# A change to a kernel

A Trainium2 kernel in Tile. Each change is traced through the code before it is run; then its result is given, and at the end why.

## The inputs

From the reference program:

~~~python
kernel_name = 'mk_gps_d1_gnn_r8_d37a01'
~~~

The reference program's inputs, by name, type and shape:

~~~text
x: float32 [6250, 256]
src: int32 [100000]
dst: int32 [100000]
L0_gnn_W_w: float32 [256, 256]
L0_gnn_W_b: float32 [256]
L0_gnn_a_w: float32 [512]
L0_gnn_a_b: float32 [1]
L0_mix_Wq: float32 [256, 256]
L0_mix_Wkv: float32 [512, 256]
L0_mix_Wproj: float32 [256, 256]
L0_mix_bproj: float32 [256]
L0_ffn_router_w: float32 [8, 256]
L0_ffn_w1: float32 [8, 256, 256]
L0_ffn_b1: float32 [8, 256]
L0_ffn_w2: float32 [8, 256, 256]
L0_ffn_b2: float32 [8, 256]
~~~

## The kernel

This version passes the check below. Parts that the changes do not touch are left out, as marked.

~~~python
import struct
from contextlib import ExitStack
import concourse.bass as bass
import concourse.tile as tile
from concourse import mybir
from concourse.masks import make_identity
from concourse._compat import with_exitstack
F32 = mybir.dt.float32
F16 = mybir.dt.float16
BF16 = mybir.dt.bfloat16
I32 = mybir.dt.int32
I16 = mybir.dt.int16
# ... lines 13 to 15 left out
AX = mybir.AxisListType
PSUM = bass.MemoryType.PSUM
DRAM = bass.MemoryType.DRAM
P = 128
N = 6250
D = 256
E = 100000
H = 8
NX = 8
NT = (N + P - 1) // P
NP = NT * P
CH = 17
CAP = CH * P
SLOTS = P * 1024
KB = 0x3C000000
PADSRC = 7000
# ... lines 32 to 42 stand in the diff
    nc = tc.nc
    V, S, G, T, SP = nc.vector, nc.scalar, nc.gpsimd, nc.tensor, nc.sync
    cpool = ctx.enter_context(tc.tile_pool(name="const", bufs=1))
    dpool = ctx.enter_context(tc.tile_pool(name="dram", bufs=1, space=DRAM))
    def const(shape, dt, name):
        return cpool.tile(shape, dt, name=name, tag=name)
# ... lines 49 to 54 stand in the diff
    ident16 = const([P, P], F16, "ident16")
    V.tensor_copy(ident16, ident)
    ones = const([P, P], F32, "ones")
    V.memset(ones, 1.0)
    ones16 = const([P, P], F16, "ones16")
    V.memset(ones16, 1.0)
    mhalf = const([P, GR], F32, "mhalf")
    V.memset(mhalf, -0.5)
    iota_sc = const([P, P, CH], F16, "iota_sc")
    G.iota(iota_sc, pattern=[[1, P], [0, CH]], base=0, channel_multiplier=0,
           allow_small_or_imprecise_dtypes=True)
    nid = const([P, NT], F32, "nid")
    G.iota(nid, pattern=[[P, NT]], base=0, channel_multiplier=1,
           allow_small_or_imprecise_dtypes=True)
    frd = const([P, NT, 2], F32, "frd")
    frm = const([P, NT, 4], BF16, "frm")
    st_i = const([1, NT + 1], I32, "st_i")
    shift = const([P, 1], F32, "shift")
    w1h = const([P, 2, NX, D], F16, "w1h")
    w1l = const([P, 2, NX, D], F16, "w1l")
    w2h = const([P, 2, NX, D], F16, "w2h")
    w2l = const([P, 2, NX, D], F16, "w2l")
    rwh = const([P, 2, NX], F16, "rwh")
    rwl = const([P, 2, NX], F16, "rwl")
    b1t = const([P, 2, NX], F32, "b1t")
    b2s = const([P, GR, D], F16, "b2s")
    c3s = [const([P, GR, 4, NX], F16, f"c3_{i}") for i in range(2)]
    def split(hi, lo, v):
# ... lines 83 to 167 stand in the diff
                SP.dma_start(out=xt[:, :n, :],
                             in_=x[full[0] * P:(full[0] + n) * P, :].rearrange("(n p) d -> p n d", p=P))
# ... lines 170 to 325 stand in the diff
            G.iota(ip, pattern=[[0, 1]], base=0, channel_multiplier=1)
            for c in range(7):
                V.tensor_scalar(sgi[:, c:c + 1], ip, c, 3, op0=ALU.logical_shift_right, op1=ALU.bitwise_and)
            V.tensor_scalar(sgi[:, 7:8], ip, 1, None, op0=ALU.bitwise_and)
            V.tensor_copy(sg[:, 0:8], sgi)
            V.tensor_scalar(sg[:, 0:7], sg[:, 0:7], -1.5, None, op0=ALU.add)
            V.tensor_tensor(sg[:, 0:7], sg[:, 0:7], sg[:, 0:7], op=ALU.mult)
            V.tensor_scalar(sg[:, 0:7], sg[:, 0:7], 1.0, None, op0=ALU.is_gt)
            V.tensor_scalar(sg[:, 0:7], sg[:, 0:7], 2.0, -1.0, op0=ALU.mult, op1=ALU.add)
            V.tensor_scalar(sg[:, 8:9], sg[:, 7:8], -2.0, 1.0, op0=ALU.mult, op1=ALU.add)
# ... lines 336 to 362 stand in the diff
                    neg(cur.rearrange("p (g s) -> p g s", s=4 * b)[:, :, b:3 * b])
                elif k == 10:
                    neg(cur[:, :512], sg[:, 8:9])
                    neg(cur[:, 512:], sg[:, 9:10])
                else:
# ... lines 368 to 387 stand in the diff
            V.tensor_scalar(s32, cur.bitcast(I32), 13, 0x1FFF, op0=ALU.logical_shift_right, op1=ALU.bitwise_and)
# ... lines 389 to 423 stand in the diff
    nid_e = const([P, NX], F32, "nid_e")
    G.iota(nid_e, pattern=[[1, NX]], base=0, channel_multiplier=0, allow_small_or_imprecise_dtypes=True)
    def row(v):
        return v.unsqueeze(1).to_broadcast([P, P, CH])
    A = {}
    M = {}
    def keys(t):
        a = A[t] = {}
        reg = SP.value_load(st_i[0:1, t:t + 1], min_val=0, max_val=E)
        key = mp.tile([P, CH], I32, name="key", bufs=3)
        SP.dma_start(out=key, in_=keys_d[bass.ds(reg, CAP)].rearrange("(p c) -> p c", p=P))
        a["srow"] = mp.tile([P, CAP], I16, name="srow", bufs=3)
        SP.dma_start(out=a["srow"], in_=srcs_d[bass.ds(reg, CAP)].partition_broadcast(P))
        a["key"] = key
    def rest(t):
        a = A[t]
        a["x2"] = mp.tile([P, D], F32, name="x2", bufs=4)
        SP.dma_start(out=a["x2"], in_=x2p_d[t // GR][(t % GR) * P:(t % GR + 1) * P, :])
    def index(t):
        a = A[t]
        a["di"] = mp.tile([P, CH], I32, name="di", bufs=3)
        V.tensor_scalar(a["di"], a["key"], 0x1FFF, None, op0=ALU.bitwise_and)
        si = mp.tile([P, CH], I32, name="si", bufs=2)
        V.tensor_scalar(si, a["key"], 13, 0x1FFF, op0=ALU.logical_shift_right, op1=ALU.bitwise_and)
        a["sl"] = mp.tile([P, CH], F16, name="sl", bufs=4)
        V.tensor_scalar(a["sl"], si, float(-t * P), None, op0=ALU.add)
    def gather(t):
        a = A[t]
        a["g32"] = gp.tile([P, CH, RF], F32, name="gt")
        a["gt"] = a["g32"].bitcast(F16)
        a["fd"] = a["g32"][:, :, P + 1]
        for c in range(CH):
            if c == 5 and ok(t - 3):
                power(t - 3)
            G.indirect_dma_start(out=a["g32"][:, c, :], out_offset=None, in_=table[:, :],
                                 in_offset=bass.IndirectOffsetOnAxis(ap=a["di"][:, c:c + 1], axis=0))
    def power(t):
        a = A[t]
        G.tensor_tensor(a["rs"], a["rs"], mhalf[:, 0:1], op=ALU.pow)
    def one_hot(t):
# ... lines 464 to 467 left out
        a["st"] = mp.tile([P, CAP], BF16, name="st")
        V.tensor_scalar(a["st"], a["srow"], nid[:, t:t + 1], None, op0=ALU.is_equal)
        tick()
    def seg_max(t):
        a = A[t]
        fp = mp.tile([P, CH], F16, name="fp")
        V.tensor_scalar(fp, a["fd"], shift, None, op0=ALU.add)
        tick()
        mm = mp.tile([P, P, CH], F16, name="mm", bufs=1)
        V.tensor_tensor(mm, a["oh"], row(fp), op=ALU.mult)
# ... lines 478 to 514 left out
        V.scalar_tensor_tensor(z, z, 0.2, z, op0=ALU.mult, op1=ALU.max)
# ... lines 516 to 519 left out
    def weight(t):
        a = A[t]
        wh = mp.tile([P, CH], F16, name="wh")
# ... lines 523 to 543 left out
    def head(t):
# ... lines 545 to 550 left out
        a["mv"] = mp.tile([P, 2], F32, name="mv2")
        bst = mp.tile([P, 6], F32, name="bst2")
        x2 = a["x2"]
# ... lines 554 to 565 left out
    def norm(t):
# ... lines 567 to 573 left out
        x2, rs = a["x2"], a["rs"]
        nm = mp.tile([P, 1], F32, name="nm2")
        r1 = mp.tile([P, 1], F32, name="r12")
        V.scalar_tensor_tensor(nm, a["mv"][:, 0:1], -1.0, rs, op0=ALU.mult, op1=ALU.mult)
        yield
        V.tensor_scalar(r1, rs, 1.0, None, op0=ALU.add)
        yield
        tt = mp.tile([P, D], F32, name="tt")
        cat = mp.tile([P, 2, D], F16, name="cat2")
        S.activation(cat[:, 0, :], x2, AF.Identity, scale=rs, bias=nm)
        S.activation(tt, x2, AF.Identity, scale=rs, bias=nm)
# ... lines 585 to 590 left out
        SP.dma_start(out=m["tT"][:, :, i * P:(i + 1) * P], in_=cat.rearrange("p a d -> p (a d)"), transpose=True)
# ... lines 592 to 598 left out
        for kc in range(2):
# ... lines 600 to 623 left out
    def combine(b):
# ... lines 625 to 653 left out
        c3 = m["c3"] = c3s[b % 2]
# ... lines 655 to 666 left out
    def bias2(b):
        m = M[b]
        n = m["n"]
        for i in range(0, n, 2):
            k = min(2, n - i)
            pb = ps1.tile([P, 2, D], F32, name="pb", tag="py", bufs=3)
# ... lines 673 to 676 left out
    def ffn1(u, fs):
        w = u["w"]
        for f in fs:
# ... lines 680 to 695 left out
            u["hs"].append((h32, h16))
    def split_h(u, f):
        w = u["w"]
        h32, h16 = u["hs"][f]
        l16 = mp.tile([P, GR * P], F16, name="l16", bufs=4)
        V.tensor_tensor(l16[:, :w], h32[:, :w], h16[:, :w], op=ALU.subtract)
        tick()
        u["ls"].append(l16)
    def ffn2(u, lo, hi):
        hs, ls = u["hs"], u["ls"]
        for b, e, i, o in u["rows"][lo:hi]:
            m = M[b]
            c = slice(o, o + P)
            py = ps1.tile([P, D], F32, name="py", tag="py", bufs=3)
            k = 0
            for f in range(2):
                for h_, w in ((hs[f][1], w2h), (ls[f], w2h), (hs[f][1], w2l)):
                    T.matmul(py, h_[:, c], w[:, f, e, :], start=(k == 0), stop=(k == 5))
                    k += 1
            acc = m["acc"]
            V.scalar_tensor_tensor(acc[:, i, :], py, m["cw"][:, i, e:e + 1], acc[:, i, :], op0=ALU.mult, op1=ALU.add)
            tick()
            if e == NX - 1:
                t = BATCH[b][i]
                r = rows_of(t)
                SP.dma_start(out=out[t * P:t * P + r, :], in_=acc[:r, i, :])
    def take():
        if not units:
            return None
        u = dict(parts=[], rows=[], w=0, hs=[], ls=[])
        while units and u["w"] + M[units[0][0]]["n"] * P <= GR * P:
            b, e = units.pop(0)
            n = M[b]["n"]
            u["parts"].append((b, e, u["w"]))
            u["rows"] += [(b, e, i, u["w"] + i * P) for i in range(n)]
# ... lines 731 to 735 left out
    for n in sizes:
        t0 = sum(len(q) for q in BATCH)
        BATCH.append(list(range(t0, t0 + n)))
        for i in range(n):
            where[t0 + i] = (len(BATCH) - 1, i)
    assert sum(sizes) == NT
    units = []
    chains = []
    def tick(k=1):
        for _ in range(k):
            for c in list(chains):
                if next(c, "end") == "end":
                    chains.remove(c)
# ... lines 749 to 756 stand in the diff
        keys(2)
        index(0)
        index(1)
        gather(0)
        one_hot(0)
        pend = full = picked = ready = None
        s_ = 0
        while True:
            s_ += 1
            t = s_ - 1
            g = s_ - 2
            h = s_ - 3
            if h > NT and not units and pend is None and full is None and picked is None and ready is None:
                break
            if ok(s_ + 2):
                keys(s_ + 2)
            if ok(t):
                rest(t)
            if ok(s_):
                gather(s_)
            elif ok(h):
                power(h)
            if ready is not None:
                units += [(ready, e) for e in range(NX)]
# ... lines 781 to 783 left out
            up = pend
            if ok(s_ + 1):
                index(s_ + 1)
            if ok(g):
                aggregate(g)
            if picked is not None:
                chains.append(combine(picked))
            if full is not None:
                chains.append(choose(full))
            if ok(t):
                seg_max(t)
            if up:
                split_h(up, 0)
                split_h(up, 1)
            if ok(g):
                hd = head(g)
                next(hd)
                chains.append(hd)
            if ua:
                ffn1(ua, [0])
            if ok(t):
# ... lines 805 to 848 left out
def kernel(**inputs):
# ... lines 850 to 856 left out
    for name in _INS:
        a = _np.ascontiguousarray(inputs[name])
        arrays[f"in_{name}_dram"] = a
        args.append(nc.dram_tensor(f"in_{name}_dram", a.shape, _mybir.dt.from_np(a.dtype), kind="ExternalInput").ap())
    for i, (shape, dtype) in enumerate(_OUTS):
        dt = _mybir.dt.from_np(_np.dtype(dtype))
        args.append(nc.dram_tensor(f"out_{i}_dram", shape, dt, kind="ExternalOutput").ap())
# ... lines 864 to 868 left out
~~~

## The check

Each version is built for the chip and then run in the instruction-level simulator with its race detector on. The run must end, and the outputs must be finite and agree with the reference within bounds. A version can fail by a data race, a semaphore race, a deadlock, NaN or inf, wrong values, a read of memory that it has not written, or a refusal by the build. The simulator fills memory that was never written with NaN and refuses most reads of bytes that still belong to an earlier tile. Tile gives a tile its slot at its first write; tiles of one tag take their slots in the order in which the code first writes them, while other ready work may be reordered; a deadlock over slots is found when the kernel is built.

## Change 1, to the kernel above

~~~diff
--- before.py
+++ after.py
@@ -32,11 +32,14 @@
 RW = 516
 RF = RW // 2
 GR = 4
+SHARE, SWAP = 0.55, 2.5
 TILE_GROUPS = [list(range(g, min(g + GR, NT))) for g in range(0, NT, GR)]
 def bits_to_float(b):
     return struct.unpack("<f", struct.pack("<I", b))[0]
 def rows_of(t):
     return min(P, N - t * P)
+def ok(t):
+    return 0 <= t < NT
 @with_exitstack
 def gps_kernel(ctx: ExitStack, tc: tile.TileContext, x, src, dst, W_w, W_b, a_w, a_b,
                Wq, Wkv, Wproj, bproj, router_w, w1, b1, w2, b2, out):
@@ -49,6 +52,7 @@
     table = dpool.tile([NP, RF], F32, name="table")
     keys_d = dpool.tile([SLOTS], I32, name="keys_d")
     srcs_d = dpool.tile([SLOTS], I16, name="srcs_d")
+    q_d = [dpool.tile([len(g) * P, D], F32, name=f"q_d{i}") for i, g in enumerate(TILE_GROUPS)]
     x2p_d = [dpool.tile([len(g) * P, D], F32, name=f"x2p_d{i}") for i, g in enumerate(TILE_GROUPS)]
     ident = const([P, P], F32, "ident")
     make_identity(nc, ident)
@@ -83,85 +87,22 @@
         S.copy(hi, v)
         V.tensor_tensor(lo, v, hi, op=ALU.subtract)
     with ExitStack() as pro:
+        pro.enter_context(tc.manual_schedule())
         wp = pro.enter_context(tc.tile_pool(name="pro", bufs=1))
         rp = pro.enter_context(tc.tile_pool(name="prot", bufs=2))
-        srt_ps = pro.enter_context(tc.tile_pool(name="srtp", bufs=1, space=PSUM))
         pps = pro.enter_context(tc.tile_pool(name="pps", bufs=1, space=PSUM))
         sI = wp.tile([125, 800], I32, name="sI")
         SP.dma_start(out=sI, in_=src.rearrange("(p c) -> p c", p=125))
         dI = wp.tile([125, 800], I32, name="dI")
         S.dma_start(out=dI, in_=dst.rearrange("(p c) -> p c", p=125))
         K0 = wp.tile([P, 1024], F32, name="K0")
-        G.memset(K0, bits_to_float(KB | (PADSRC << 13)))
+        V.memset(K0, bits_to_float(KB | (PADSRC << 13)))
         V.tensor_scalar(sI, sI, 13, KB, op0=ALU.logical_shift_left, op1=ALU.bitwise_or)
         V.tensor_tensor(K0[:125, :800].bitcast(I32), sI, dI, op=ALU.bitwise_or)
-        def load_T(dst_h, dst_l, w, rows):
-            for r in range(0, rows, P):
-                wt = rp.tile([P, D], F32, name="wt", tag="xn")
-                SP.dma_start(out=wt, in_=w[r:r + P, :])
-                for kc in range(2):
-                    p = pps.tile([P, 512], F32, name="p_wt", tag="xt")
-                    T.transpose(p[:, :P], wt[:, kc * P:(kc + 1) * P], ident)
-                    if dst_l is None:
-                        S.copy(dst_h[:, kc, r:r + P], p[:, :P])
-                    else:
-                        split(dst_h[:, kc, r:r + P], dst_l[:, kc, r:r + P], p[:, :P])
-        NW = D + 2
-        weh = wp.tile([P, 2, NW], F16, name="weh")
-        wel = wp.tile([P, 2, NW], F16, name="wel")
-        we = wp.tile([P, 2, NW], F32, name="we")
-        SP.dma_start(out=we[:, :, :D], in_=W_w.rearrange("(k p) o -> p k o", p=P))
-        acol = wp.tile([P, 4], F32, name="acol")
-        with nc.allow_non_contiguous_dma(reason="a_w by column"):
-            SP.dma_start(out=acol, in_=a_w.rearrange("(j p) -> p j", p=P))
-        wwt = wp.tile([P, 2, D], F32, name="wwt")
-        load_T_tmp = wwt
-        for r in range(2):
-            for kc in range(2):
-                p = pps.tile([P, 512], F32, name="p_wt", tag="xt")
-                T.transpose(p[:, :P], we[:, r, kc * P:(kc + 1) * P], ident)
-                S.copy(load_T_tmp[:, kc, r * P:(r + 1) * P], p[:, :P])
-        for r in range(2):
-            p = pps.tile([P, 512], F32, name="p_wt", tag="xt")
-            for kc in range(2):
-                T.matmul(p[:, :2], wwt[:, kc, r * P:(r + 1) * P], acol[:, kc::2],
-                         start=(kc == 0), stop=(kc == 1))
-            S.copy(we[:, r, D:], p[:, :2])
-        split(weh, wel, we)
-        be = wp.tile([1, NW], F32, name="be")
-        SP.dma_start(out=be[:, :D], in_=W_b[None, :])
-        bcol = wp.tile([P, 2], F32, name="bcol")
-        ab = wp.tile([1, 1], F32, name="ab")
-        with nc.allow_non_contiguous_dma(reason="bias by column"):
-            SP.dma_start(out=bcol, in_=W_b.rearrange("(k p) -> p k", p=P))
-            SP.dma_start(out=ab, in_=a_b[None, :])
-        p = pps.tile([P, 512], F32, name="p_wt", tag="xt")
-        for kc in range(2):
-            T.matmul(p[0:1, :2], bcol[:, kc:kc + 1], acol[:, kc::2], start=(kc == 0), stop=(kc == 1))
-        S.copy(be[:, D:], p[0:1, :2])
-        V.tensor_tensor(be[:, D + 1:], be[:, D + 1:], ab, op=ALU.add)
-        def bias_rows(b, w, name):
-            hl = wp.tile([1, 2, w], F16, name=name + "1")
-            split(hl[:, 0, :], hl[:, 1, :], b)
-            two = wp.tile([2, w], F16, name=name)
-            SP.dma_start(out=two[0:1, :], in_=hl[:, 0, :])
-            SP.dma_start(out=two[1:2, :], in_=hl[:, 1, :])
-            return two
-        be2 = bias_rows(be, NW, "be2")
-        wkvh = wp.tile([P, 2, 2 * D], F16, name="wkvh")
-        wkvl = wp.tile([P, 2, 2 * D], F16, name="wkvl")
-        load_T(wkvh, wkvl, Wkv, 2 * D)
-        wqh = wp.tile([P, 2, D], F16, name="wqh")
-        wql = wp.tile([P, 2, D], F16, name="wql")
-        load_T(wqh, wql, Wq, D)
-        wpt = wp.tile([P, 2, D], F32, name="wpt")
-        load_T(wpt, None, Wproj, D)
-        bp = wp.tile([1, D], F32, name="bp")
-        SP.dma_start(out=bp, in_=bproj[None, :])
-        bp2 = bias_rows(bp, D, "bp2")
-        xT = wp.tile([P, 4, NP], F16, name="xT")
-        def load_x(g):
-            xt = rp.tile([P, GR, D], F32, name="xt", tag="big")
+        xts = {}
+        def load_x(gi):
+            g = TILE_GROUPS[gi]
+            xt = xts[gi] = rp.tile([P, GR, D], F32, name="xt", bufs=4)
             full = [t for t in g if rows_of(t) == P]
             if full:
                 n = len(full)
@@ -170,156 +111,357 @@
             for i, t in enumerate(g):
                 r = rows_of(t)
                 if r < P:
-                    G.memset(xt[:, i, :], 0.0)
+                    V.memset(xt[:, i, :], 0.0)
                     SP.dma_start(out=xt[:r, i, :], in_=x[t * P:t * P + r, :])
-            return xt
+        def scratch(name):
+            return pps.tile([P, 512], F32, name=name, tag="kq", bufs=2)
+        def load_T(parts, w, rows):
+            for r in range(0, rows, P):
+                wt = rp.tile([P, D], F32, name="wt")
+                SP.dma_start(out=wt, in_=w[r:r + P, :])
+                p = scratch("p_wt")
+                for kc in range(2):
+                    T.transpose(p[:, kc * P:(kc + 1) * P], wt[:, kc * P:(kc + 1) * P], ident)
+                pv = p[:, :2 * P].rearrange("p (k r) -> p k r", k=2)
+                d = parts(r)
+                if len(d) == 1:
+                    S.copy(d[0], pv)
+                else:
+                    split(d[0], d[1], pv)
+        NW = D + 2
+        weh = wp.tile([P, 2, NW], F16, name="weh")
+        wel = wp.tile([P, 2, NW], F16, name="wel")
+        kqh = wp.tile([P, 2, 2 * D], F16, name="kqh")
+        kql = wp.tile([P, 2, 2 * D], F16, name="kql")
+        wvh = wp.tile([P, 2, D], F16, name="wvh")
+        wvl = wp.tile([P, 2, D], F16, name="wvl")
+        wpt = wp.tile([P, 2, D], F32, name="wpt")
+        def bias_rows(b, w, name):
+            hl = wp.tile([1, 2, w], F16, name=name + "1")
+            split(hl[:, 0, :], hl[:, 1, :], b)
+            two = wp.tile([2, w], F16, name=name)
+            SP.dma_start(out=two[0:1, :], in_=hl[:, 0, :])
+            SP.dma_start(out=two[1:2, :], in_=hl[:, 1, :])
+            return two
+        load_x(0)
+        we = wp.tile([P, 2, NW], F32, name="we")
+        SP.dma_start(out=we[:, :, :D], in_=W_w.rearrange("(k p) o -> p k o", p=P))
+        acol = wp.tile([P, 4], F32, name="acol")
+        bcol = wp.tile([P, 2], F32, name="bcol")
+        ab = wp.tile([1, 1], F32, name="ab")
+        be = wp.tile([1, NW], F32, name="be")
+        bp = wp.tile([1, D], F32, name="bp")
+        with nc.allow_non_contiguous_dma(reason="vectors by column"):
+            SP.dma_start(out=acol, in_=a_w.rearrange("(j p) -> p j", p=P))
+            SP.dma_start(out=bcol, in_=W_b.rearrange("(k p) -> p k", p=P))
+            SP.dma_start(out=ab, in_=a_b[None, :])
+        SP.dma_start(out=be[:, :D], in_=W_b[None, :])
+        SP.dma_start(out=bp, in_=bproj[None, :])
+        load_x(1)
+        W = {}
+        def weights():
+            wwt = wp.tile([P, 2, D], F32, name="wwt")
+            for r in range(2):
+                p = scratch("p_wt")
+                for kc in range(2):
+                    T.transpose(p[:, kc * P:(kc + 1) * P], we[:, r, kc * P:(kc + 1) * P], ident)
+                S.copy(wwt[:, :, r * P:(r + 1) * P], p[:, :2 * P].rearrange("p (k r) -> p k r", k=2))
+            p = scratch("p_wt")
+            for r in range(2):
+                for kc in range(2):
+                    T.matmul(p[:, 2 * r:2 * r + 2], wwt[:, kc, r * P:(r + 1) * P], acol[:, kc::2],
+                             start=(r == 0 and kc == 0), stop=(r == 1 and kc == 1))
+            pb = scratch("p_wb")
+            for kc in range(2):
+                T.matmul(pb[0:1, :2], bcol[:, kc:kc + 1], acol[:, kc::2], start=(kc == 0), stop=(kc == 1))
+            S.copy(we[:, :, D:], p[:, 0:4].rearrange("p (r c) -> p r c", r=2))
+            S.copy(be[:, D:], pb[0:1, :2])
+            split(weh, wel, we)
+            yield .6
+            V.tensor_tensor(be[:, D + 1:], be[:, D + 1:], ab, op=ALU.add)
+            W["be2"] = bias_rows(be, NW, "be2")
+            yield .5
+            load_T(lambda r: (kqh[:, :, r:r + P], kql[:, :, r:r + P]), Wkv[0:D, :], D)
+            yield .7
+            load_T(lambda r: (kqh[:, :, D + r:D + r + P], kql[:, :, D + r:D + r + P]), Wq, D)
+            yield .7
+            load_T(lambda r: (wvh[:, :, r:r + P], wvl[:, :, r:r + P]), Wkv[D:2 * D, :], D)
+            yield .7
+            load_T(lambda r: (wpt[:, :, r:r + P],), Wproj, D)
+            W["bp2"] = bias_rows(bp, D, "bp2")
+            yield .3
         def mm3(ps, lh, w_h, w_l, last):
             k = 0
             for kc in range(2):
                 for a, b in ((lh[kc], w_h), (lh[2 + kc], w_h), (lh[kc], w_l)):
                     T.matmul(ps, a, b[:, kc, :], start=(k == 0), stop=(k == 5 and last))
                     k += 1
-        def elu_exp(ps):
-            neg_ = rp.tile([P, D], F32, name="eneg")
-            S.activation(neg_, ps, AF.Relu, scale=-1.0)
-            e_ = rp.tile([P, D], F32, name="eexp")
+        ctx_ps = pps.tile([P, 512], F32, name="ctx_ps")
+        XS, XN, XP = {}, {}, {}
+        RT = {}
+        def stats(t):
+            gi, i = divmod(t, GR)
+            if i == 0:
+                XS[gi] = [rp.tile([P, GR, 2], F32, name="bmv", bufs=3), rp.tile([P, GR], F32, name="rstd", bufs=3),
+                          rp.tile([P, GR], F32, name="nmr", bufs=3)]
+            mv, rstd, nmr = XS[gi]
+            st = rp.tile([P, 6], F32, name="bst")
+            V.bn_stats(st, xts[gi][:, i, :])
+            V.bn_aggr(mv[:, i, :], st)
+            n = len(TILE_GROUPS[gi])
+            if i == n - 1:
+                G.tensor_scalar(rstd[:, :n], mv[:, :n, 1], 1e-5, None, op0=ALU.add)
+                G.tensor_tensor(rstd[:, :n], rstd[:, :n], mhalf[:, :n], op=ALU.pow)
+                G.tensor_tensor(nmr[:, :n], mv[:, :n, 0], rstd[:, :n], op=ALU.mult)
+                G.tensor_scalar(nmr[:, :n], nmr[:, :n], -1.0, None, op0=ALU.mult)
+        def norm_x(t):
+            gi, i = divmod(t, GR)
+            mv, rstd, nmr = XS[gi]
+            xi = xts[gi][:, i, :]
+            xn = rp.tile([P, D], F32, name="xn")
+            cat = rp.tile([P, 2, D], F16, name="cat")
+            S.activation(cat[:, 0, :], xi, AF.Identity, scale=rstd[:, i:i + 1], bias=nmr[:, i:i + 1])
+            S.activation(xn, xi, AF.Identity, scale=rstd[:, i:i + 1], bias=nmr[:, i:i + 1])
+            G.tensor_tensor(cat[:, 1, :], xn, cat[:, 0, :], op=ALU.subtract)
+            xT = XN[t] = rp.tile([P, 4, P], F16, name="xT", bufs=4)
+            SP.dma_start(out=xT, in_=cat.rearrange("p a d -> p (a d)"), transpose=True)
+        def products(t):
+            lh = [XN[t][:, j, :] for j in range(4)]
+            pw = pps.tile([P, 512], F32, name="p_wh", tag="wh", bufs=2)
+            mm3(pw[:, :NW], lh, weh, wel, False)
+            T.matmul(pw[:, :NW], ones16[0:2, :], W["be2"], start=False, stop=True)
+            pk = pps.tile([P, 512], F32, name="p_kq", tag="kq", bufs=2)
+            mm3(pk, lh, kqh, kql, True)
+            pv = pps.tile([P, D], F32, name="p_v", tag="v")
+            mm3(pv, lh, wvh, wvl, True)
+            XP[t] = (pw, pk, pv)
+            del XN[t]
+        def evacuate(t):
+            gi, i = divmod(t, GR)
+            pw, pk, pv = XP.pop(t)
+            if i == 0:
+                RT[gi] = rp.tile([P, GR, RF], F32, name="rt32")
+            rt32 = RT[gi]
+            rt = rt32.bitcast(F16)
+            neg_ = rp.tile([P, 2 * D], F32, name="eneg")
+            S.activation(neg_, pk, AF.Relu, scale=-1.0)
+            v1 = rp.tile([P, D], F32, name="v1", bufs=3)
+            S.copy(v1, pv)
+            e_ = rp.tile([P, 2 * D], F32, name="eexp")
             S.activation(e_, neg_, AF.Exp, scale=-1.0)
-            return e_
-        ctx_ps = pps.tile([P, 512], F32, name="ctx_ps", tag="ctx")
-        def project(g):
-            xt = load_x(g)
+            w32 = rp.tile([P, D], F32, name="w32")
+            S.copy(rt[:, i, :D], pw[:, :D])
+            S.copy(w32, pw[:, :D])
+            S.copy(frd[:, t, :], pw[:, D:NW])
+            G.tensor_tensor(rt[:, i, D + 4:RW], w32, rt[:, i, :D], op=ALU.subtract)
+            kq = rp.tile([P, 2 * D], F32, name="kq1", bufs=3)
+            V.scalar_tensor_tensor(kq, pk, 0.0, e_, op0=ALU.max, op1=ALU.add)
+            SP.dma_start(out=q_d[gi][i * P:(i + 1) * P, :], in_=kq[:, D:])
+            XP[t] = (kq, v1)
+            g = TILE_GROUPS[gi]
             n = len(g)
-            st = rp.tile([P, GR, 6], F32, name="bst")
-            mv = rp.tile([P, GR, 2], F32, name="bmv")
-            rstd = rp.tile([P, GR], F32, name="rstd")
-            nmr = rp.tile([P, GR], F32, name="nmr")
-            for i in range(n):
-                V.bn_stats(st[:, i, :], xt[:, i, :])
-                V.bn_aggr(mv[:, i, :], st[:, i, :])
-            G.tensor_scalar(rstd[:, :n], mv[:, :n, 1], 1e-5, None, op0=ALU.add)
-            G.tensor_tensor(rstd[:, :n], rstd[:, :n], mhalf[:, :n], op=ALU.pow)
-            G.tensor_tensor(nmr[:, :n], mv[:, :n, 0], rstd[:, :n], op=ALU.mult)
-            G.tensor_scalar(nmr[:, :n], nmr[:, :n], -1.0, None, op0=ALU.mult)
-            rt32 = rp.tile([P, GR, RF], F32, name="rt32")
-            rt = rt32.bitcast(F16)
-            G.memset(rt[:, :, D:D + 2], 1.0)
-            for i, t in enumerate(g):
-                c0 = t * P
-                r = rows_of(t)
-                xn = rp.tile([P, D], F32, name="xn", tag="xn")
-                S.activation(xn, xt[:, i, :], AF.Identity, scale=rstd[:, i:i + 1], bias=nmr[:, i:i + 1])
-                cat = rp.tile([P, 2, D], F16, name="cat", tag="cat")
-                S.activation(cat[:, 0, :], xt[:, i, :], AF.Identity, scale=rstd[:, i:i + 1], bias=nmr[:, i:i + 1])
-                G.tensor_tensor(cat[:, 1, :], xn, cat[:, 0, :], op=ALU.subtract)
-                SP.dma_start(out=xT[:, :, c0:c0 + P], in_=cat.rearrange("p a d -> p (a d)"), transpose=True)
-                lh = [xT[:, j, c0:c0 + P] for j in range(4)]
-                pw = pps.tile([P, 512], F32, name="p_wh", tag="wh")
-                mm3(pw[:, :NW], lh, weh, wel, False)
-                T.matmul(pw[:, :NW], ones16[0:2, :], be2, start=False, stop=True)
-                w32 = rp.tile([P, NW], F32, name="w32")
-                S.copy(w32, pw[:, :NW])
-                S.copy(rt[:, i, :D], pw[:, :D])
-                G.tensor_tensor(rt[:, i, D + 4:RW], w32[:, :D], rt[:, i, :D], op=ALU.subtract)
-                G.tensor_copy(frd[:, t, :], w32[:, D:])
-                G.tensor_copy(rt32[:, i, P + 1:P + 2], w32[:, D:D + 1])
-                pk = pps.tile([P, 512], F32, name="p_kv", tag="kv")
-                mm3(pk, lh, wkvh, wkvl, True)
-                ek = elu_exp(pk[:, :D])
-                k1 = rp.tile([P, D], F32, name="k1", tag="k1")
-                V.scalar_tensor_tensor(k1, pk[:, :D], 0.0, ek, op0=ALU.max, op1=ALU.add)
-                v1 = rp.tile([P, D], F32, name="v1", tag="v1")
-                S.copy(v1, pk[:, D:])
-                for hh in range(2):
-                    cs = slice(hh * P, (hh + 1) * P)
-                    T.matmul(ctx_ps[:, cs], v1[:r, cs], k1[:r, cs], start=(t == 0 and hh == 0), stop=False)
-                T.matmul(ctx_ps[:, 2 * P:2 * P + D], ones[:r, :], k1[:r, :], start=False, stop=(t == NT - 1))
-            SP.dma_start(out=table[g[0] * P:(g[0] + n) * P, :].rearrange("(n p) w -> p n w", p=P),
-                         in_=rt32[:, :n, :])
-        for g in TILE_GROUPS:
-            project(g)
-        for dh, dl, w in ((w1h, w1l, w1), (w2h, w2l, w2)):
-            for e in range(0, NX, 2):
-                ws = rp.tile([P, 2, 2, D], F32, name="ws", tag="big")
+            if i == n - 1:
+                V.memset(rt[:, :, D:D + 2], 1.0)
+                V.tensor_copy(rt32[:, :n, P + 1], frd[:, g[0]:g[0] + n, 0])
+                SP.dma_start(out=table[g[0] * P:(g[0] + n) * P, :].rearrange("(n p) w -> p n w", p=P),
+                             in_=rt32[:, :n, :])
+        def context(t):
+            kq, v1 = XP.pop(t)
+            r = rows_of(t)
+            for hh in range(2):
+                cs = slice(hh * P, (hh + 1) * P)
+                T.matmul(ctx_ps[:, cs], v1[:r, cs], kq[:r, cs], start=(t == 0 and hh == 0), stop=False)
+                T.matmul(ctx_ps[:, 2 * P + hh:2 * P + hh + 1], kq[:r, cs], ones[:r, 0:1], start=False,
+                         stop=(t == NT - 1 and hh == 1))
+        def experts():
+            for dh, dl, w in ((w1h, w1l, w1), (w2h, w2l, w2)):
+                for e in range(0, NX, 2):
+                    ws = rp.tile([P, 2, 2, D], F32, name="ws")
+                    for kc in range(2):
+                        SP.dma_start(out=ws[:, kc, :, :],
+                                     in_=w[e:e + 2, kc * P:(kc + 1) * P, :].rearrange("e p f -> p e f"))
+                    yield
+                    S.copy(dh[:, :, e:e + 2, :], ws)
+                    G.tensor_tensor(dl[:, :, e:e + 2, :], ws, dh[:, :, e:e + 2, :], op=ALU.subtract)
+                    yield
+        def small_weights():
+            rws = wp.tile([NX, D], F32, name="rws")
+            SP.dma_start(out=rws, in_=router_w)
+            with nc.allow_non_contiguous_dma(reason="b1 by column"):
                 for kc in range(2):
-                    SP.dma_start(out=ws[:, kc, :, :], in_=w[e:e + 2, kc * P:(kc + 1) * P, :].rearrange("e p f -> p e f"))
-                G.tensor_copy(dh[:, :, e:e + 2, :], ws)
-                G.tensor_tensor(dl[:, :, e:e + 2, :], ws, dh[:, :, e:e + 2, :], op=ALU.subtract)
-        rws = wp.tile([NX, D], F32, name="rws")
-        SP.dma_start(out=rws, in_=router_w)
-        for kc in range(2):
-            p = pps.tile([P, 512], F32, name="p_wt", tag="xt")
-            T.transpose(p[:, :NX], rws[:, kc * P:(kc + 1) * P], ident[:NX, :NX])
-            split(rwh[:, kc, :], rwl[:, kc, :], p[:, :NX])
-        with nc.allow_non_contiguous_dma(reason="b1 by column"):
+                    SP.dma_start(out=b1t[:, kc, :], in_=b1[:, kc * P:(kc + 1) * P].rearrange("e p -> p e"))
+            b2f = wp.tile([3 * NX, D], F32, name="b2f")
+            for j in range(3):
+                SP.dma_start(out=b2f[j * NX:(j + 1) * NX, :], in_=b2)
+            V.memset(b2s, 0.0)
+            for c3 in c3s:
+                V.memset(c3, 0.0)
+            yield 0.
+            p = scratch("p_wt")
             for kc in range(2):
-                SP.dma_start(out=b1t[:, kc, :], in_=b1[:, kc * P:(kc + 1) * P].rearrange("e p -> p e"))
-        b2f = wp.tile([3 * NX, D], F32, name="b2f")
-        for j in range(3):
-            SP.dma_start(out=b2f[j * NX:(j + 1) * NX, :], in_=b2)
-        b2h = wp.tile([3 * NX, D], F16, name="b2h")
-        S.copy(b2h, b2f)
-        b2l = wp.tile([3 * NX, D], F16, name="b2l")
-        V.tensor_tensor(b2l, b2f, b2h, op=ALU.subtract)
-        G.memset(b2s, 0.0)
-        for c3 in c3s:
-            G.memset(c3, 0.0)
-        for i in range(GR):
-            SP.dma_start(out=b2s[32 * i:32 * i + 2 * NX, i, :], in_=b2h[0:2 * NX, :])
-            SP.dma_start(out=b2s[32 * i + 2 * NX:32 * i + 3 * NX, i, :], in_=b2l[2 * NX:, :])
+                T.transpose(p[:, kc * NX:(kc + 1) * NX], rws[:, kc * P:(kc + 1) * P], ident[:NX, :NX])
+            split(rwh, rwl, p[:, :2 * NX].rearrange("p (k e) -> p k e", k=2))
+            b2h = wp.tile([3 * NX, D], F16, name="b2h")
+            S.copy(b2h, b2f)
+            b2l = wp.tile([3 * NX, D], F16, name="b2l")
+            V.tensor_tensor(b2l, b2f, b2h, op=ALU.subtract)
+            for i in range(GR):
+                SP.dma_start(out=b2s[32 * i:32 * i + 2 * NX, i, :], in_=b2h[0:2 * NX, :])
+                SP.dma_start(out=b2s[32 * i + 2 * NX:32 * i + 3 * NX, i, :], in_=b2l[2 * NX:, :])
+            yield .5
         ksum = wp.tile([P, D], F32, name="ksum")
-        S.copy(ksum, ctx_ps[:, 2 * P:])
-        rks = wp.tile([P, D], F32, name="rks")
-        V.tensor_scalar(rks, ksum, 1e-30, None, op0=ALU.max)
-        V.reciprocal(rks, rks)
-        ctxT = wp.tile([P, 2, P], F32, name="ctxT")
-        G.memset(ctxT, 0.0)
-        for hh in range(2):
-            for j in range(4):
-                b = slice(j * 32, (j + 1) * 32)
-                c = slice(hh * P + j * 32, hh * P + (j + 1) * 32)
-                V.tensor_tensor(ctxT[b, hh, b], ctx_ps[b, c], rks[b, c], op=ALU.mult)
         mph = wp.tile([P, 2, D], F16, name="mph")
         mpl = wp.tile([P, 2, D], F16, name="mpl")
-        for hh in range(2):
-            p = pps.tile([P, 512], F32, name="p_wt", tag="xt")
-            T.matmul(p[:, :D], ctxT[:, hh, :], wpt[:, hh, :], start=True, stop=True)
-            split(mph[:, hh, :], mpl[:, hh, :], p[:, :D])
-        def mix(gi, g):
-            n = len(g)
-            xt = load_x(g)
-            x2 = rp.tile([P, GR, D], F32, name="x2s")
-            den = rp.tile([P, GR, H], F32, name="den")
-            qks = []
-            for i, t in enumerate(g):
-                c0 = t * P
-                pq = pps.tile([P, 512], F32, name="p_q", tag="kv")
-                mm3(pq[:, :D], [xT[:, j, c0:c0 + P] for j in range(4)], wqh, wql, True)
-                eq = elu_exp(pq[:, :D])
-                q1 = rp.tile([P, D], F32, name="q1", tag="xn")
-                V.scalar_tensor_tensor(q1, pq[:, :D], 0.0, eq, op0=ALU.max, op1=ALU.add)
-                qk = rp.tile([P, D], F32, name="qk", bufs=GR)
-                G.tensor_tensor(qk, q1, ksum, op=ALU.mult)
-                V.tensor_reduce(den[:, i, :], qk.rearrange("p (h d) -> p h d", h=H), axis=AX.X, op=ALU.add)
-                qks.append(qk)
-            V.tensor_scalar(den[:, :n, :], den[:, :n, :], 1e-6, None, op0=ALU.max)
-            V.reciprocal(den[:, :n, :], den[:, :n, :])
-            for i, t in enumerate(g):
-                q2 = rp.tile([P, D], F32, name="q2", tag="k1")
-                G.tensor_tensor(q2.rearrange("p (h d) -> p h d", h=H), qks[i].rearrange("p (h d) -> p h d", h=H),
-                                den[:, i, :].unsqueeze(2).to_broadcast([P, H, D // H]), op=ALU.mult)
-                cat = rp.tile([P, 2, D], F16, name="cat", tag="cat")
-                S.copy(cat[:, 0, :], q2)
-                G.tensor_tensor(cat[:, 1, :], q2, cat[:, 0, :], op=ALU.subtract)
-                qT = rp.tile([P, 4, P], F16, name="qT")
-                SP.dma_start(out=qT, in_=cat.rearrange("p a d -> p (a d)"), transpose=True)
-                po = pps.tile([P, 512], F32, name="p_o", tag="wh")
-                mm3(po[:, :D], [qT[:, j, :] for j in range(4)], mph, mpl, False)
-                T.matmul(po[:, :D], ones16[0:2, :], bp2, start=False, stop=True)
-                V.tensor_tensor(x2[:, i, :], po[:, :D], xt[:, i, :], op=ALU.add)
-            SP.dma_start(out=x2p_d[gi].rearrange("(n p) d -> p n d", p=P), in_=x2[:, :n, :])
-        for gi, g in enumerate(TILE_GROUPS):
-            mix(gi, g)
-        with tc.high_priority():
+        def fold():
+            kc4 = wp.tile([P, 4], F32, name="kc4")
+            S.copy(kc4[:, 0:2], ctx_ps[:, 2 * P:2 * P + 2])
+            V.tensor_scalar(kc4[:, 2:4], kc4[:, 0:2], 1e-30, None, op0=ALU.max)
+            V.reciprocal(kc4[:, 2:4], kc4[:, 2:4])
+            kb = wp.tile([P, 4, P], F32, name="kb")
+            V.tensor_copy(kb, kc4.unsqueeze(2).to_broadcast([P, 4, P]))
+            p = scratch("p_ks")
+            for j in range(4):
+                T.matmul(p[:, j * P:(j + 1) * P], kb[:, j, :], ident, start=(j == 0), stop=(j == 3))
+            S.copy(ksum, p[:, :D])
+            rks = wp.tile([P, D], F32, name="rks")
+            S.copy(rks, p[:, D:])
+            ctxT = wp.tile([P, 2, P], F32, name="ctxT")
+            V.memset(ctxT, 0.0)
+            for hh in range(2):
+                for j in range(4):
+                    b = slice(j * 32, (j + 1) * 32)
+                    c = slice(hh * P + j * 32, hh * P + (j + 1) * 32)
+                    V.tensor_tensor(ctxT[b, hh, b], ctx_ps[b, c], rks[b, c], op=ALU.mult)
+            p = scratch("p_mp")
+            for hh in range(2):
+                T.matmul(p[:, hh * D:(hh + 1) * D], ctxT[:, hh, :], wpt[:, hh, :], start=(hh == 0), stop=(hh == 1))
+            split(mph, mpl, p.rearrange("p (h d) -> p h d", h=2))
+        QG, QK, QT, PO = {}, {}, {}, {}
+        def load_q(gi):
+            load_x(gi)
+            n = len(TILE_GROUPS[gi])
+            QG[gi] = rp.tile([P, GR, D], F32, name="qg", bufs=3)
+            SP.dma_start(out=QG[gi][:, :n, :], in_=q_d[gi].rearrange("(n p) d -> p n d", p=P))
+        def scale_q(t):
+            gi, i = divmod(t, GR)
+            qk = QG[gi][:, i, :]
+            G.tensor_tensor(qk, qk, ksum, op=ALU.mult)
+        def den_q(t):
+            gi, i = divmod(t, GR)
+            qk = QG[gi][:, i, :]
+            den = rp.tile([P, H], F32, name="den")
+            V.tensor_reduce(den, qk.rearrange("p (h d) -> p h d", h=H), axis=AX.X, op=ALU.add)
+            V.tensor_scalar(den, den, 1e-6, None, op0=ALU.max)
+            V.reciprocal(den, den)
+            q2 = rp.tile([P, D], F32, name="q2")
+            G.tensor_tensor(q2.rearrange("p (h d) -> p h d", h=H), qk.rearrange("p (h d) -> p h d", h=H),
+                            den.unsqueeze(2).to_broadcast([P, H, D // H]), op=ALU.mult)
+            cat = rp.tile([P, 2, D], F16, name="cat")
+            S.copy(cat[:, 0, :], q2)
+            G.tensor_tensor(cat[:, 1, :], q2, cat[:, 0, :], op=ALU.subtract)
+            qT = QT[t] = rp.tile([P, 4, P], F16, name="qT", bufs=4)
+            SP.dma_start(out=qT, in_=cat.rearrange("p a d -> p (a d)"), transpose=True)
+        def out_q(t):
+            qT = QT.pop(t)
+            po = PO[t] = pps.tile([P, 512], F32, name="p_o", tag="wh", bufs=2)
+            mm3(po[:, :D], [qT[:, j, :] for j in range(4)], mph, mpl, False)
+            T.matmul(po[:, :D], ones16[0:2, :], W["bp2"], start=False, stop=True)
+        def add_q(t):
+            gi, i = divmod(t, GR)
+            xt = xts[gi]
+            V.tensor_tensor(xt[:, i, :], PO.pop(t)[:, :D], xt[:, i, :], op=ALU.add)
+            n = len(TILE_GROUPS[gi])
+            if i == n - 1:
+                SP.dma_start(out=x2p_d[gi].rearrange("(n p) d -> p n d", p=P), in_=xt[:, :n, :])
+        cnt = wp.tile([P, NT + 1], F32, name="cnt")
+        negb = wp.tile([P, NT + 1], F32, name="negb")
+        for t in range(NT + 1):
+            G.memset(negb[:, t:t + 1], -bits_to_float(KB | (t * P << 13)) if t == 0 else
+                     -bits_to_float((KB | (t * P << 13)) - 1))
+        V.memset(cnt[:, 0:1], 800.0)
+        def count(t):
+            sgn = rp.tile([P, 800], BF16, name="sgn", bufs=1)
+            S.activation(sgn[:125], K0[:125, :800], AF.Sign, bias=negb[:125, t:t + 1], scale=1.0,
+                         accum_out=cnt[:125, t:t + 1])
+        def starts():
+            cps = scratch("cps")
+            T.matmul(cps[0:1, :NT + 1], ones[:125, 0:1], cnt[:125, :], start=True, stop=True)
+            V.tensor_scalar(st_i, cps[0:1, :NT + 1], -0.5, 0.5 * E, op0=ALU.mult, op1=ALU.add)
+        def pieces():
+            V.tensor_copy(frm[:, :, 0], frd[:, :, 1])
+            fra = wp.tile([P, NT], F32, name="fra")
+            V.tensor_tensor(fra, frd[:, :, 1], frm[:, :, 0], op=ALU.subtract)
+            V.tensor_copy(frm[:, :, 1], fra)
+            V.tensor_tensor(fra, fra, frm[:, :, 1], op=ALU.subtract)
+            V.tensor_copy(frm[:, :, 2], fra)
+            mn = wp.tile([P, 1], F32, name="mn")
+            V.tensor_reduce(mn, frd[:, :, 0], axis=AX.X, op=ALU.min)
+            p = scratch("p_mn")
+            T.transpose(p[0:1, :P], mn, ident)
+            mn1 = wp.tile([1, 1], F32, name="mn1")
+            V.tensor_reduce(mn1, p[0:1, :P], axis=AX.X, op=ALU.min)
+            V.tensor_scalar(mn1, mn1, -1.0, 1.0, op0=ALU.mult, op1=ALU.add)
+            p = scratch("p_sh")
+            T.matmul(p[:, 0:1], ones[0:1, :], mn1, start=True, stop=True)
+            V.tensor_copy(shift, p[:, 0:1])
+        def background():
+            yield from weights()
+            ex = experts()
+            for t in range(8):
+                stats(t)
+                yield .4
+            for t in range(4):
+                norm_x(t)
+                yield .1
+            load_x(2)
+            for r in range(-1, NT + 1):
+                if ok(r):
+                    evacuate(r)
+                    yield .65
+                if ok(r + 1):
+                    products(r + 1)
+                if ok(r + 4) and r + 4 >= 4:
+                    norm_x(r + 4)
+                if ok(r + 8) and r + 8 >= 8:
+                    stats(r + 8)
+                    yield .45
+                if ok(r - 1):
+                    context(r - 1)
+                if (r + 4) % GR == GR - 1 and (r + 4) // GR + 3 < len(TILE_GROUPS):
+                    load_x((r + 4) // GR + 3)
+                if r % 3 == 1:
+                    next(ex, None)
+            fold()
+            yield 1.5
+            load_q(0)
+            load_q(1)
+            yield 0.
+            yield from small_weights()
+            pieces()
+            yield .8
+            for t in range(3):
+                scale_q(t)
+            for r in range(-4, NT + 1):
+                if ok(r + 6) and r + 6 >= 3:
+                    if (r + 8) % GR == 0 and 2 <= (r + 8) // GR < len(TILE_GROUPS):
+                        load_q((r + 8) // GR)
+                    scale_q(r + 6)
+                if ok(r + 4):
+                    den_q(r + 4)
+                    yield .6
+                if ok(r):
+                    out_q(r)
+                if ok(r - 1):
+                    add_q(r - 1)
+                    yield .35
+                c = r + 5
+                if 1 <= c <= NT:
+                    count(c)
+                next(ex, None)
+            for _ in ex:
+                pass
+            starts()
+        def sort():
             sgi = wp.tile([P, 8], I32, name="sgi")
             sg = wp.tile([P, 10], F32, name="sg")
             ip = wp.tile([P, 1], I32, name="ip")
@@ -336,27 +478,25 @@
             V.tensor_scalar(sg[:, 9:10], sg[:, 7:8], 2.0, -1.0, op0=ALU.mult, op1=ALU.add)
             def neg(v, s=-1.0):
                 V.tensor_scalar(v, v, s, None, op0=ALU.mult)
-            def stage(d, s_, w, in_psum):
+            def stage(d, s_, w, hi=None):
                 sv = s_.rearrange("p (g two s) -> p g two s", two=2, s=w)
                 dv = d.rearrange("p (g two s) -> p g two s", two=2, s=w)
-                hi = sv[:, :, 1, :]
-                if in_psum:
-                    up = rp.tile([P, 512], F32, name="srtu")
-                    uv = up.rearrange("p (g s) -> p g s", s=w)
-                    S.copy(uv, hi)
-                    hi = uv
+                hi = sv[:, :, 1, :] if hi is None else hi.rearrange("p (g s) -> p g s", s=w)
                 V.tensor_tensor(dv[:, :, 0, :], sv[:, :, 0, :], hi, op=ALU.min)
                 V.tensor_tensor(dv[:, :, 1, :], sv[:, :, 0, :], hi, op=ALU.max)
-            def swap_layout(s_):
-                ps = srt_ps.tile([P, 1024], F32, name="srtp", tag="srtp")
+            def swap_layout(s_, w):
+                ps = pps.tile([P, 1024], F32, name="srtp")
                 for j in range(8):
                     T.transpose(ps[:, j * P:(j + 1) * P], s_[:, j * P:(j + 1) * P], ident)
-                return ps
+                up = rp.tile([P, 512], F32, name="srtu")
+                S.copy(up.rearrange("p (g s) -> p g s", s=w),
+                       ps.rearrange("p (g two s) -> p g two s", two=2, s=w)[:, :, 1, :])
+                return ps, up
             cur = rp.tile([P, 1024], F32, name="srt")
             V.tensor_copy(cur, K0)
             for k in range(1, 18):
                 b = 1 << (k - 1)
-                ps = False
+                hi = None
                 if k == 1:
                     neg(cur.rearrange("p (g two s) -> p g two s", two=2, s=2)[:, :, 1, :])
                 elif k <= 9:
@@ -368,20 +508,22 @@
                     neg(cur, sg[:, k - 11:k - 10])
                 if k >= 11:
                     w = 1 << (k - 11)
-                    cur = swap_layout(cur)
-                    ps = True
+                    cur, hi = swap_layout(cur, w)
+                    yield "swap"
                     while w >= 1:
                         d = rp.tile([P, 1024], F32, name="srt")
-                        stage(d, cur, w, ps)
-                        cur, ps = d, False
+                        stage(d, cur, w, hi)
+                        yield "stage"
+                        cur, hi = d, None
                         w //= 2
-                    cur = swap_layout(cur)
-                    ps = True
+                    cur, hi = swap_layout(cur, 512)
+                    yield "swap"
                 w = 1 << (min(k, 10) - 1)
                 while w >= 1:
                     d = rp.tile([P, 1024], F32, name="srt")
-                    stage(d, cur, w, ps)
-                    cur, ps = d, False
+                    stage(d, cur, w, hi)
+                    yield "stage"
+                    cur, hi = d, None
                     w //= 2
             SP.dma_start(out=keys_d.rearrange("(p c) -> p c", p=P), in_=cur.bitcast(I32))
             s32 = wp.tile([P, 1024], I32, name="s32")
@@ -389,35 +531,18 @@
             s16 = wp.tile([P, 1024], I16, name="s16")
             V.tensor_copy(s16, s32)
             SP.dma_start(out=srcs_d.rearrange("(p c) -> p c", p=P), in_=s16)
-        cnt = wp.tile([P, NT + 1], F32, name="cnt")
-        negb = wp.tile([P, NT + 1], F32, name="negb")
-        for t in range(NT + 1):
-            G.memset(negb[:, t:t + 1], -bits_to_float(KB | (t * P << 13)) if t == 0 else
-                     -bits_to_float((KB | (t * P << 13)) - 1))
-        for t in range(1, NT + 1):
-            sgn = rp.tile([P, 800], BF16, name="sgn")
-            S.activation(sgn[:125], K0[:125, :800], AF.Sign, bias=negb[:125, t:t + 1], scale=1.0,
-                         accum_out=cnt[:125, t:t + 1])
-        V.memset(cnt[:, 0:1], 800.0)
-        cps = pps.tile([P, 512], F32, name="cps", tag="xt")
-        T.matmul(cps[0:1, :NT + 1], ones[:125, 0:1], cnt[:125, :], start=True, stop=True)
-        V.tensor_scalar(st_i, cps[0:1, :NT + 1], -0.5, 0.5 * E, op0=ALU.mult, op1=ALU.add)
-        V.tensor_copy(frm[:, :, 0], frd[:, :, 1])
-        fra = wp.tile([P, NT], F32, name="fra")
-        V.tensor_tensor(fra, frd[:, :, 1], frm[:, :, 0], op=ALU.subtract)
-        V.tensor_copy(frm[:, :, 1], fra)
-        V.tensor_tensor(fra, fra, frm[:, :, 1], op=ALU.subtract)
-        V.tensor_copy(frm[:, :, 2], fra)
-        mn = wp.tile([P, 1], F32, name="mn")
-        V.tensor_reduce(mn, frd[:, :, 0], axis=AX.X, op=ALU.min)
-        p = pps.tile([P, 512], F32, name="p_wt", tag="xt")
-        T.transpose(p[0:1, :P], mn, ident)
-        mn1 = wp.tile([1, 1], F32, name="mn1")
-        V.tensor_reduce(mn1, p[0:1, :P], axis=AX.X, op=ALU.min)
-        V.tensor_scalar(mn1, mn1, -1.0, 1.0, op0=ALU.mult, op1=ALU.add)
-        p = pps.tile([P, 512], F32, name="p_wt", tag="xt")
-        T.matmul(p[:, 0:1], ones[0:1, :], mn1, start=True, stop=True)
-        V.tensor_copy(shift, p[:, 0:1])
+        bg = background()
+        credit = 0.0
+        for ev in sort():
+            credit += SHARE if ev == "stage" else SWAP
+            while credit > 0:
+                c = next(bg, None)
+                if c is None:
+                    credit = -1e9
+                    break
+                credit -= c
+        for _ in bg:
+            pass
     gp = ctx.enter_context(tc.tile_pool(name="gp", bufs=3))
     mp = ctx.enter_context(tc.tile_pool(name="mp", bufs=2))
     ps1 = ctx.enter_context(tc.tile_pool(name="ps1", bufs=1, space=PSUM))
@@ -749,8 +874,6 @@
     def flush():
         while chains:
             tick()
-    def ok(t):
-        return 0 <= t < NT
     with tc.manual_schedule():
         keys(0)
         keys(1)
~~~

### Trace

1. The hunks, in order.
- Constants: `SHARE`, `SWAP` are added and `ok` moves to the top.
- `q_d`: 13 new DRAM tiles beside `x2p_d`.
- Prologue: `tc.manual_schedule()` is entered, the pool `srt_ps` goes, and `K0` is filled by `V.memset`. `load_x` keeps `xts`, tag `xt`, 4 slots.
- Weights, statistics, normalisation, products, evacuation, context, experts, fold and the q phase become functions. Their tags include `kq`, `wh`, `v`, `xT`, `qg`, `qT`, `kq1`, `v1`, `rt32`.
- `background()` orders them. `sort()` becomes a generator whose yields buy background work; `swap_layout` returns `ps, up`.
- The old `cnt`/`pieces` tail and the second `ok` go.

2. PSUM. `kq` 2 banks, `ctx_ps` 1, `wh` 2, `v` 1 (1 KiB padded to a bank), `srtp` [P,1024] F32 2 banks. The total is 8, exactly what exists. `ps1` opens after `pro` closes. Closed.

3. SBUF, roughly. Constants are about 43 KiB and `wp` about 47 KiB. `rp`: `xt` 16, `qg` 12, `rt32` 8, `srt` 8, `ws` 8, `kq1` 6, and the rest bring it to about 93 KiB. Near 183 KiB against the roughly 208 KiB usable on trn2; the margin is far above 5 KiB.

4. Accumulation flags. In `weights`, `start=(r == 0 and kc == 0)` clears the bank's bits, so columns 2:4 are overwritten by their first matmul, then added to. In `context`, the only `start` is t=0, hh=0; the two single columns at 256 and 257 find clear bits. The Trainium skill's PSUM page states this rule: a first matmul clears the whole bank's bits on the 32-partition quadrants it writes, and later groups there on disjoint columns, whose first matmul has no `start`, overwrite. No other group uses the `ctx_ps` bank. Closed.

5. `fold`. `kc4[:, hh]` holds the sum of k down column cs. `T.matmul(p[:, j*P:...], kb[:, j, :], ident)` gives out[m,n] = kc4[n,j], so `p[:, :D]` is ksum on every row and `p[:, D:]` its reciprocal. This matches the old `ones` product. `rks` is SBUF and `ctx_ps` PSUM, one PSUM input per Vector instruction. Closed.

6. `evacuate`. `neg_` = relu(-pk), `e_` = exp(-neg_), `kq` = max(pk,0)+e_. `rt` columns: :256 by `S.copy`, 256:258 by memset 1.0, 258:260 through `rt32[..., P + 1]`, 260:516 by the `G` difference. All 516 are written before the table store at i==n-1. For group 12, n=1 and only one block is stored. Closed.

7. First loop, slots.
- `norm_x` 0..3 fill the four `xT` slots. At r=-1 `products(0)` reads the first; at r=0 `products(1)` precedes `norm_x(4)`, which takes slot 0. In the middle, r=20: `products(21)`, then `norm_x(24)` takes the slot of 20. Fine.
- `xt`: r=3 loads group 4 over group 0, whose last reader `norm_x(3)` came earlier. The last load is r=35, group 12.
- `XS` has 3 slots: `stats(12)` at r=4 replaces group 0, long finished.
- `wh`, `kq`, `v`: `evacuate(r)` precedes `products(r + 1)`, so the single `v` slot suffices.
- `kq1`/`v1`: tile r is written before `context(r - 1)` reads; two live of three.

8. Sort. `srt` has two slots, `cur` and `d`. The single `srtp` is read by the first stage after its swap, before the next swap. `hi` is built with w = 1<<(k-11), or 512 for the second swap, matching the first stage's width. `credit -= c` always meets a number, since `experts` is driven by `next(ex, None)` and never yielded from. Closed.

9. Second loop, `qg` and `xt`. `load_q(2)` comes at r=0 and `load_q(3)` at r=4; the latter replaces `qg` 0, read last by `den_q(3)` at r=-1. `scale_q(8)` at r=2 follows its load. `load_q(4)` at r=8 replaces the `xt` of group 0, stored by `add_q(3)` at r=4. The last, `load_q(12)`, is at r=40 and `scale_q(48)` at r=42. Closed.

10. Second loop, `qT`. `qT = QT[t] = rp.tile([P, 4, P], F16, name="qT", bufs=4)` is first written by the transposing DMA in `den_q`; its only reader is `mm3(po[:, :D], [qT[:, j, :] ...` in `out_q`. Within one trip the order is `den_q(r + 4)`, `yield .6`, `out_q(r)`. By hand: r=-4 writes tile 0, r=-3 tile 1, r=-2 tile 2, r=-1 tile 3; no `out_q` has run since `ok(r)` is false. All four slots are full. At r=0 `den_q(4)` comes first and needs a fifth slot, while the reader of tile 0, `out_q(0)`, is still later in the code. At r=20, tiles 20..23 are unread when tile 24 is written. The tail, r=45 on, has no such write.

11. Can the order be bent? Outside a manual schedule other ready work may be reordered, and `out_q(0)` could be lifted ahead of the write: its matmuls are on the tensor queue and need only `qT` 0, `mph`, `mpl`, `ones16`, `W["bp2"]` and a free `wh` slot, none of which hangs on the DMA of tile 4. But `pro.enter_context(tc.manual_schedule())` now covers this code. If the written order is the emitted order, the slot for tile 4 must be granted before the matmuls that release tile 0 exist, and the build meets a cycle. If only each engine's own order is kept, SP would wait while the tensor queue goes on, and nothing closes a cycle. The printed code does not settle which. In contrast to `qT`, every slot count in steps 7 and 9 fits the written order.

12. The remaining places. `wh` in the q phase: `out_q(r)` then `add_q(r - 1)`, two live of two. `count(c)` covers 1..49 and `cnt[:, 0:1]` is memset. `negb` is written before use. `frd` is complete before `pieces`. `small_weights` writes `b2s` by memset, then DMA. `experts` needs 16 steps; 17 calls occur at r=1,4,...,49, so the weights are all written. `q_d` is wholly written before `load_q`.

13. Weighing. Only step 10 leaves a fault: five tiles live on four slots, from r=0 on, in a region that asks for the written order. It would appear as a slot deadlock at the build, before any value is computed. The doubt is whether the manual order binds across engines. The forecast is a deadlock, with a real chance of passing.

Verdict before the run: it deadlocks (chance of passing: 42 in 100).

### Result

The version passed the check.

## Why change 1 passed

A near version deadlocked:

~~~text
DeadlockException: Deadlock detected!
Tile xt_3521 (needed by I-3522, InstDMACopy from kernel.py::109) is waiting for a slot of tag 'xt' (without tag= or offset=, a tile's tag is its name) of pool 'prot' (bufs=3); all of that tag's slots are held by xt_3335, xt_3339, xt_3429.
Tile cat_3593 (needed by I-3594, InstTensorCopy from kernel.py::359) is waiting for a slot of tag 'cat' (without tag= or offset=, a tile's tag is its name) of pool 'prot' (bufs=2); all of that tag's slots are held by cat_3532, cat_3570.
If the tiles on a line above must be live at the same time, raise bufs= for their tag or give some of them another tag.
  line 988, in kernel: with _tile.TileContext(nc) as tc:
~~~

From that version to this one:

~~~diff
--- before.py
+++ after.py
@@ -103,5 +103,5 @@
         def load_x(gi):
             g = TILE_GROUPS[gi]
-            xt = xts[gi] = rp.tile([P, GR, D], F32, name="xt", bufs=3)
+            xt = xts[gi] = rp.tile([P, GR, D], F32, name="xt", bufs=4)
             full = [t for t in g if rows_of(t) == P]
             if full:
@@ -171,9 +171,10 @@
                 for kc in range(2):
                     T.matmul(p[:, 2 * r:2 * r + 2], wwt[:, kc, r * P:(r + 1) * P], acol[:, kc::2],
-                             start=(r == 0 and kc == 0), stop=False)
+                             start=(r == 0 and kc == 0), stop=(r == 1 and kc == 1))
+            pb = scratch("p_wb")
             for kc in range(2):
-                T.matmul(p[0:1, 8:10], bcol[:, kc:kc + 1], acol[:, kc::2], start=False, stop=(kc == 1))
+                T.matmul(pb[0:1, :2], bcol[:, kc:kc + 1], acol[:, kc::2], start=(kc == 0), stop=(kc == 1))
             S.copy(we[:, :, D:], p[:, 0:4].rearrange("p (r c) -> p r c", r=2))
-            S.copy(be[:, D:], p[0:1, 8:10])
+            S.copy(be[:, D:], pb[0:1, :2])
             split(weh, wel, we)
             yield .6
@@ -427,6 +428,6 @@
                 if ok(r - 1):
                     context(r - 1)
-                if (r + 4) % GR == GR - 1 and (r + 4) // GR + 2 < len(TILE_GROUPS) and r + 4 >= 4:
-                    load_x((r + 4) // GR + 2)
+                if (r + 4) % GR == GR - 1 and (r + 4) // GR + 3 < len(TILE_GROUPS):
+                    load_x((r + 4) // GR + 3)
                 if r % 3 == 1:
                     next(ex, None)
@@ -442,9 +443,7 @@
                 scale_q(t)
             for r in range(-4, NT + 1):
-                if ok(r - 1) and (r - 1) % GR == GR - 1 and (r - 1) // GR + 2 < len(TILE_GROUPS):
-                    pass
                 if ok(r + 6) and r + 6 >= 3:
-                    if (r + 6) % GR == 0 and (r + 6) // GR >= 1 and (r + 6) // GR + 1 < len(TILE_GROUPS):
-                        load_q((r + 6) // GR + 1)
+                    if (r + 8) % GR == 0 and 2 <= (r + 8) // GR < len(TILE_GROUPS):
+                        load_q((r + 8) // GR)
                     scale_q(r + 6)
                 if ok(r + 4):
~~~

The place most easily broken is the `xt` tag in the q phase. `add_q` works inside `xts[gi]` and frees it only with its store to `x2p_d`, an SP DMA. The reloading DMA also goes on SP, so a reload placed before that store waits for something behind it on the same queue.

In the near version, with `bufs=3`, `load_q(0)`, `load_q(1)` and `load_q(2)` fill all three slots. `load_q(3)` comes at r=2, but group 0's store comes in `add_q(3)` at r=4. The held ids fit: `xt_3335` and `xt_3339` are neighbours, likely groups 0 and 1, and `xt_3429` likely group 2. The `cat` wait is likely a result: the transposes that would free `cat_3532` and `cat_3570` sit behind the blocked load on SP.

Now `name="xt", bufs=4` gives group 3 a fourth slot. `load_q(4)`, the first to reuse group 0's, comes at r=8, four trips after the store. The slot count decides: with three slots the new timing still puts `load_q(3)` before `add_q(3)` within r=4 (not run).

`qT` holds because its slots are freed by the tensor queue, which does not wait for tile 4's transpose. These rules come from the code and the message.

On a chip. No chip run of this version is shown, and a pass in the simulator leaves that open.

The trace in hindsight. Step 11 left the order open, and 13 rested on it; step 10 is true as a count. Step 11's cycle, met if the written order is the emitted order, does not arise here: only each engine's own order is kept, and the waiting write is on SP and the release is on the tensor queue. "All four slots are full. At r=0 `den_q(4)` comes first" is a correct count, but step 11 left open whether the written order binds across engines, and step 13 ranked the unresolved case as the fault.

The printed lines show who waits. The `qT` write is `SP.dma_start(... transpose=True)`; its release is `mm3` on the tensor engine. `out_q(0)` needs tile 0's earlier transpose, the folded weights and a `wh` slot, nothing from tile 4. Step 11 itself said that engine-wise order closes no cycle. The near run agrees: tiles 4 and 5's transposes stand before `xt_3521`'s load in the code, the `qT` lines are the same, and no `qT` wait is listed.

Steps 7 and 9 found the right `xt` counts, but did not note that reload and store share SP, which makes `xt` the riskier tag.

To carry over. When a manually scheduled loop writes tile n+bufs before the code that frees tile n, and no other slot of the tag comes free, check which queues hold the waiting write and the release: the same queue in that order deadlocks, while a release on another queue that depends neither on the write nor on anything behind it on its queue can proceed.
